# A change to a kernel

A Trainium2 kernel in raw Bass. Each change is traced through the code before it is run; then its result is given, and at the end why.

## The inputs

From the reference program:

~~~python
kernel_name = 'mk_early_fusion_embed_d1_tok_img768_r4_56ce98'
~~~

The reference program's inputs, by name, type and shape:

~~~text
x: float32 [8, 3, 96, 96]
x_txt: int32 [8, 128]
mask_BS_i1_0: int32 [8, 128]
L0_tok_conv_w: float32 [192, 3, 16, 16]
L0_tok_conv_b: float32 [192]
L0_tok_pos_table: float32 [1024, 192]
L0_txt_emb_word: float32 [8000, 192]
L0_txt_emb_pos: float32 [1024, 192]
L0_txt_emb_ln_s: float32 [192]
L0_txt_emb_ln_b: float32 [192]
L0_txt_Wq: float32 [4, 192, 192]
L0_txt_bq: float32 [4, 192]
L0_txt_Wk: float32 [4, 192, 192]
L0_txt_bk: float32 [4, 192]
L0_txt_Wv: float32 [4, 192, 192]
L0_txt_bv: float32 [4, 192]
L0_txt_Wo: float32 [4, 192, 192]
L0_txt_bo: float32 [4, 192]
L0_txt_ln1_s: float32 [4, 192]
L0_txt_ln1_b: float32 [4, 192]
L0_txt_W1: float32 [4, 192, 768]
L0_txt_b1: float32 [4, 768]
L0_txt_W2: float32 [4, 768, 192]
L0_txt_b2: float32 [4, 192]
L0_txt_ln2_s: float32 [4, 192]
L0_txt_ln2_b: float32 [4, 192]
L0_attn_w_q: float32 [192, 192]
L0_attn_w_k: float32 [192, 192]
L0_attn_w_v: float32 [192, 192]
L0_attn_w_o: float32 [192, 192]
L0_attn_b_o: float32 [192]
L0_ffn_in_weight: float32 [768, 192]
L0_ffn_in_bias: float32 [768]
L0_ffn_out_weight: float32 [768, 192]
~~~

## The kernel

This version passes the check below. Parts that the changes do not touch are left out, as marked.

~~~python
from contextlib import ExitStack
import numpy as np
import concourse.bass as bass
from concourse import mybir
F32 = mybir.dt.float32
F32R = mybir.dt.float32r
I32 = mybir.dt.int32
U32 = mybir.dt.uint32
ALU = mybir.AluOpType
ACT = mybir.ActivationFunctionType
AX_X = mybir.AxisListType.X
B, T, D, H, HD, L, FF = 8, 128, 192, 12, 16, 4, 768
IMG_SIDE, PATCH, CH = 96, 16, 3
NI = (IMG_SIDE // PATCH) ** 2
N = NI + T
NH = N // 2
KT, KD = 2, 96
HG, R, PADH = 3, 4, 32
QKP = HG * R * PADH
FC = FF // 128
PW = CH * PATCH * PATCH
PC = PW // 128
IT, IP = 4, 2 * NI
PAIRS = B // 2
STEPS = L * PAIRS
W = 64
VA = HD + 1
SCALE = 0.25
MASKED = -1e30
PADKEYS = W
EPS_TXT, EPS_JOINT = 1e-12, 1e-5
VOCAB = 8000
TS = 6
JG, JR = 4, 3
JS = 2 * JG
def program(nc, a_, out):
    ctx = ExitStack()
    with ctx:
        def sb(name, shape, dt=F32):
            return ctx.enter_context(nc.sbuf_tensor(name, shape, dt))
        def sem(name):
            return ctx.enter_context(nc.semaphore(name))
        def sems(name, n):
            return [sem(f"{name}{i}") for i in range(n)]
        joined = nc.dram_tensor("joined", (B, N, D), F32, kind="Internal").ap()
        qkv_dram = [nc.dram_tensor(f"{n}_dram", (B, N * D), F32, kind="Internal").ap() for n in "qkv"]
# ... lines 47 to 52 left out
        wo = sb("wo", [KD + 1, KT, D])
        w1 = sb("w1", [KD + 1, KT, FF])
        w2 = sb("w2", [128, FC, D])
# ... lines 56 to 77 left out
        hid = sb("hid", [128, STEPS + PAIRS, 2, D])
        free = hid[:].rearrange("p s u d -> p (s u d)")
        def borrowed(slot, n):
            return free[:, slot * 2 * D:slot * 2 * D + n]
# ... lines 82 to 86 left out
        hT = sb("hT", [KD + 1, KT, 2 * T])
# ... lines 88 to 92 left out
        va = sb("va", [128, 2, H, VA])
# ... lines 94 to 100 left out
        aT = sb("aT", [KD + 1, KT, 2 * T])
# ... lines 102 to 106 left out
        h1b = sb("h1b", [128, 2, D])
# ... lines 108 to 136 left out
        jn1 = sb("jn1", [NH, 2, D])
        jx1T = h1T[:, :, 0:2 * NH]
        jf = f[:, :, 0:2 * NH]
        jout = sb("jout", [NH, 2, D])
        bank = [ctx.enter_context(nc.psum_tensor(f"bank{i}", [128, 512], F32)) for i in range(8)]
        S_BANK, T_BANK, O_BANK, M_BANK = bank[0:2], bank[2:4], bank[4], bank[5:8]
        UP_AT, QK_AT = (0, 1, 2), (0, 1, 2)
        JUP_AT, JQ_AT, JK_AT = (1, 0), (2, 1), (0, 2)
        s_ids, s_embtab, s_mask, s_patches, s_conv, s_const = (sem(f"s_{n}_loaded") for n in (
            "ids", "embtab", "mask", "patches", "conv", "const"))
        s_jw = sem("s_joint_weights_loaded")
        s_words = sems("s_words_loaded", PAIRS)
        dma_w = {n: sem(f"s_dma_{n}") for n in ("wqkv", "wo", "ln1", "w1", "w2", "ln2")}
# ... lines 150 to 159 left out
        s_pair_in, s_hT_ps, s_hT = sem("s_pair_in"), sem("s_hT_psum"), sem("s_hT")
        s_qk_ps, s_kh, s_qk = sem("s_qk_psum"), sem("s_qk_high"), sem("s_qk_split")
        def qk(s, hg):
            return HG * s + hg + 1
        s_v_ps, s_va = sem("s_v_psum"), sem("s_va")
        s_score, s_masked, s_max, s_centred, s_prob, s_pT_ps, s_pT, s_pv = (sem(f"s_{n}") for n in (
            "score", "masked", "max", "centred", "prob", "pT_psum", "pT", "pv"))
        def group(s, i):
            return TS * s + i + 1
        s_norm = sems("s_norm", 3)
        s_att, s_aT_ps, s_aT, s_wo_ps = sem("s_att"), sem("s_aT_psum"), sem("s_aT"), sem("s_wo_psum")
        s_z = sems("s_z", 2)
        s_st, s_mv, s_ve, s_rs = sems("s_stats", 2), sems("s_mean_var", 2), sems("s_var_eps", 2), sems("s_rstd", 2)
        s_scl = sems("s_scaled", 2)
        s_h1, s_h1b, s_h1T_ps, s_h1T = sem("s_h1"), sem("s_h1_with_bias"), sem("s_h1T_psum"), sem("s_h1T")
        s_up, s_gelu, s_down = sems("s_up_psum", 3), sems("s_gelu", 3), sem("s_down_psum")
# ... lines 176 to 179 left out
        def sixth(n, i):
            return 6 * n + i + 1
# ... lines 182 to 189 left out
        def half_of(b, c):
            return 2 * b + c + 1
        def nth(b, i):
            return JS * b + i + 1
# ... lines 194 to 213 left out
            def load(name, l):
                if name == "w2":
                    sp.dma_start(w2[:], a_["w2"][bass.ds(l, 1)].rearrange("o (c p) d -> p (o c) d", p=128)).then_inc(dma_w[name], 16)
                    sp.dma_start(b2[:], a_["b2"][bass.ds(l, 1), :].partition_broadcast(128).rearrange("p o d -> p (o d)")).then_inc(dma_w[name], 16)
                elif name in ("ln1", "ln2"):
                    src = a_[name][bass.ds(l, 1)].rearrange("o a d -> (o a) d").partition_broadcast(128)
                    sp.dma_start({"ln1": ln1, "ln2": ln2}[name][:], src).then_inc(dma_w[name], 16)
                else:
                    dst = {"wqkv": wqkv, "wo": wo, "w1": w1}[name]
                    sp.dma_start(dst[:], a_[name][bass.ds(l, 1)].rearrange("o p k d -> (o p) k d")).then_inc(dma_w[name], 16)
# ... lines 224 to 243 left out
            def to_joined(p):
                sp.wait_ge(s_hid, STEPS + p + 1)
                for b in (2 * p, 2 * p + 1):
                    sp.dma_start(joined[b, NI:N], hid[:, STEPS + p, b % 2, :]).then_inc(s_img_stored, 16)
                sp.wait_ge(s_img_stored, 16 * (2 + 2 * p + 2))
                for b in (2 * p, 2 * p + 1):
                    sp.dma_start(x[:, b], joined[b].rearrange("(p u) d -> p u d", u=2)).then_inc(s_x, 16)
                sp.wait_ge(s_x, 32 * p + 32)
            def store_qkv(p):
                for u in range(2):
                    for j in range(3):
                        sp.wait_ge(s_qkv_sb, sixth(p, 3 * u + j))
                        sp.dma_start(qkv_dram[j][2 * p + u].rearrange("(p c) -> p c", c=2 * D),
                                     qkv[3 * u + j][:].rearrange("p u d -> p (u d)")).then_inc(s_qkv_stored[3 * u + j], 16)
            def load_heads(b):
                for j in range(3):
                    src = qkv_dram[j][bass.ds(b, 1), :].rearrange("o (h p c) -> p (o h) c", h=H, c=2 * HD)
                    sp.dma_start(raw[j].rearrange("p h u d -> p h (u d)"), src).then_inc(s_heads[j], 16)
# ... lines 262 to 275 left out
            def next_heads(b):
                sp.wait_ge(j_qdup, b + 1)
                sp.wait_ge(j_kdup, b + 1)
                sp.wait_ge(j_va, b + 1)
                load_heads(b + 1)
# ... lines 281 to 290 left out
        def _(pool):
# ... lines 292 to 309 left out
            for p in range(PAIRS):
                pool.wait_ge(s_e[2], p + 1)
                g.tensor_scalar(e_var[:, 2 * p:2 * p + 2], e_mv[:, 2 * p:2 * p + 2, 1], EPS_TXT, None, ALU.add).then_inc(s_evar, 1)
                pool.wait_ge(s_evar, p + 1)
                g.tensor_tensor(e_rstd[:, 2 * p:2 * p + 2], e_var[:, 2 * p:2 * p + 2], neg_half[:, 0:2], ALU.pow).then_inc(s_erstd, 1)
            g.memset(zeros[:], 0.0)
            g.memset(jva[:], 1.0).then_inc(s_pset, 1)
            def stage(s):
                pool.wait_ge(s_hid, s + 1)
                if not isinstance(s, int) or s > 0:
                    pool.wait_ge(s_hT_ps, s)
                g.tensor_copy(pair_in[:], hid[:, bass.ds(s, 1), :, :].rearrange("p o u d -> p (o u) d")).then_inc(s_pair_in, 1)
            def rstd(which, done):
                pool.wait_ge(s_mv[which], done)
                g.tensor_tensor(ve[which][:], mv[which][:, :, 1], eps[:, 0, :], ALU.add).then_inc(s_ve[which], 1)
                pool.wait_ge(s_ve[which], done)
                g.tensor_tensor(rs[which][:], ve[which][:], neg_half[:, 0:2], ALU.pow).then_inc(s_rs[which], 1)
            def centre_steps(s, lo, hi):
                for i in range(lo, hi):
                    u, hg = i // HG, i % HG
                    pool.wait_ge(s_max, group(s, i))
                    m = mx[:, u, R * hg:R * hg + R].unsqueeze(2).to_broadcast([128, R, T])
                    g.tensor_tensor(ps[i][:], ps[i][:], m, ALU.subtract).then_inc(s_centred, 1)
            def with_bias(y):
                pool.wait_ge(s_h1, y + 1)
                pool.wait_ge(ok_w["w2"], y + 1)
                pool.wait_ge(s_z[1], y + 1)
                g.tensor_tensor(h1b[:], h1[:], b2[:].unsqueeze(1).to_broadcast([128, 2, D]), ALU.add).then_inc(s_h1b, 1)
            def step(s, first=False, second=False, last=False):
                centre_steps(s, 2, 4)
                if not first:
                    rstd(0, s)
                centre_steps(s, 4, 5)
                if not first and not second:
                    rstd(1, s - 1)
                if not first:
                    with_bias(s - 1)
                centre_steps(s, 5, TS)
                if not last:
                    centre_steps(s + 1, 0, 2)
                if not last and (not isinstance(s, int) or s + 2 < STEPS):
                    stage(s + 2)
            stage(0)
            stage(1)
# ... lines 354 to 359 left out
            def x_rstd(p):
                for u in range(2):
                    pool.wait_ge(s_xmv[u], p + 1)
                    g.tensor_tensor(xve[u][:], xmv[u][:, :, 1], eps[0:NH, 1, :], ALU.add).then_inc(s_xve[u], 1)
                    pool.wait_ge(s_xve[u], p + 1)
                    g.tensor_tensor(xrs[u][:], xve[u][:], neg_half[0:NH, 0:2], ALU.pow).then_inc(s_xrs[u], 1)
# ... lines 366 to 376 left out
            def doubled(b, first):
                for j, (pad, done, used) in enumerate(((qpad, j_qdup, j_qT_ps), (kpad, j_kdup, j_kT_ps))):
                    pool.wait_ge(s_heads[j], 16 * b + 16)
                    if not first:
                        pool.wait_ge(used, 2 * b)
                    for u in range(2):
                        twice = raw[j][:, :, u, :].unsqueeze(2).to_broadcast([NH, H, 2, HD])
                        i = g.tensor_tensor(pad[:, u], twice, zeros[:].unsqueeze(1).unsqueeze(1).to_broadcast([NH, H, 2, HD]), ALU.add)
                    i.then_inc(done, 1)
            def values(b, first):
                pool.wait_ge(s_heads[2], 16 * b + 16)
                if not first:
                    pool.wait_ge(j_pv, JS * b)
                g.tensor_tensor(jva[:, :, :, 0:HD].rearrange("p u h d -> p h u d"), raw[2],
                                zeros[:].unsqueeze(1).unsqueeze(1).to_broadcast([NH, H, 2, HD]), ALU.add).then_inc(j_va, 1)
            def j_rstd(y):
                pool.wait_ge(j_mv, y + 1)
                g.tensor_tensor(xve[0][:], xmv[0][:, :, 1], eps[0:NH, 1, :], ALU.add).then_inc(j_ve, 1)
                pool.wait_ge(j_ve, y + 1)
                g.tensor_tensor(xrs[0][:], xve[0][:], neg_half[0:NH, 0:2], ALU.pow).then_inc(j_rs, 1)
# ... lines 397 to 406 left out
        @block.scalar
        def _(act):
            a = nc.scalar
            def qk_high(s, hg, first):
                act.wait_ge(s_qk_ps, qk(s, hg))
                if not first:
                    act.wait_ge(s_score, group(s - 1, HG + hg))
                ps_ = M_BANK[QK_AT[hg]]
                a.activation(q_hi[:, hg, :], ps_[:, 0:2 * T], ACT.Copy)
                for r in range(R):
                    rows_ = slice(PADH * r, PADH * r + PADH)
                    i = a.activation(k_hi[rows_, hg, :, r, :], ps_[rows_, 2 * T:4 * T].rearrange("p (u t) -> p u t", u=2), ACT.Copy)
                i.then_inc(s_kh, 1)
            def values(s, first):
                act.wait_ge(s_v_ps, s + 1)
                if not first:
                    act.wait_ge(s_pv, group(s - 1, TS - 1))
                a.activation(va[:, :, :, 0:HD], M_BANK[0][:, 0:2 * D].rearrange("p (u h d) -> p u h d", u=2, h=H), ACT.Copy).then_inc(s_va, 1)
            def transposed_attention(y, first):
                act.wait_ge(s_aT_ps, y + 1)
                if not first:
                    act.wait_ge(s_wo_ps, y)
                a.activation(aT[0:KD, :, :], M_BANK[1][0:KD, :].rearrange("p (k t) -> p k t", k=KT), ACT.Copy).then_inc(s_aT, 1)
            def gelu(y, c, first=False):
                act.wait_ge(s_up[c], y + 1)
                if c == 0 and not first:
                    act.wait_ge(s_down, y)
                a.activation(f[:, 2 * c:2 * c + 2, :], M_BANK[UP_AT[c]][:, :].rearrange("p (c t) -> p c t", c=2), ACT.Gelu).then_inc(s_gelu[c], 1)
            def prob(s, i):
                act.wait_ge(s_centred, group(s, i))
                a.activation(ps[i][:], ps[i][:], ACT.Exp, scale=SCALE).then_inc(s_prob, 1)
            def prob_T(s, i, first):
                act.wait_ge(s_pT_ps, group(s, i))
                if i >= 2:
                    act.wait_ge(s_pv, group(s, i - 2))
                elif not first:
                    act.wait_ge(s_pv, group(s - 1, i + TS - 2))
                a.activation(pT[i % 2][:], T_BANK[i % 2][:, :].rearrange("p (r t) -> p r t", r=R), ACT.Copy).then_inc(s_pT, 1)
            def step(s, first, second=False, last=False):
                if not first:
                    transposed_attention(s - 1, second)
                prob(s, 1)
                prob_T(s, 0, first)
                prob(s, 2)
                prob_T(s, 1, first)
                prob(s, 3)
                prob_T(s, 2, first)
                prob(s, 4)
                prob_T(s, 3, first)
                prob(s, 5)
                if not first:
                    gelu(s - 1, 0, second)
                prob_T(s, 4, first)
                if not first:
                    gelu(s - 1, 1)
                if not last:
                    qk_high(s + 1, 0, False)
                prob_T(s, 5, first)
                if not first:
                    gelu(s - 1, 2)
                if not last:
                    qk_high(s + 1, 1, False)
                    prob(s + 1, 0)
                    qk_high(s + 1, 2, False)
                    values(s + 1, False)
            act.wait_ge(s_vset, 1)
            act.wait_ge(s_pset, 1)
            for hg in range(HG):
# ... lines 475 to 483 left out
            def qkv_out(p, lo, hi, first=False):
                for i in range(lo, hi):
                    act.wait_ge(s_qkv_ps, sixth(p, i))
                    if not first:
                        act.wait_ge(s_qkv_stored[i], 16 * p)
                    a.activation(qkv[i][:], bank[2 + i % 3][0:NH, 0:2 * D].rearrange("p (h d) -> p h d", h=2), ACT.Copy).then_inc(s_qkv_sb, 1)
            qkv_out(0, 0, 6, True)
            qkv_out(1, 0, 3)
# ... lines 492 to 496 left out
            def j_transposed_attention(y, first):
                act.wait_ge(j_aT_ps, y + 1)
                if not first:
                    act.wait_ge(j_wo_ps, y)
                a.activation(jaT[0:KD, :, :], M_BANK[2][0:KD, 0:4 * NH].rearrange("p (k t) -> p k t", k=KT), ACT.Copy).then_inc(j_aT, 1)
            def j_q_high(b, first):
                for c in range(2):
                    act.wait_ge(j_qT_ps, half_of(b, c))
                    if c == 0 and not first:
                        act.wait_ge(j_score, nth(b - 1, JS - 1))
                    a.activation(jq_hi[:, 2 * c:2 * c + 2, :], M_BANK[JQ_AT[c]][0:JR * PADH, 0:4 * NH].rearrange("p (g t) -> p g t", g=2),
                                 ACT.Copy).then_inc(j_qh, 1)
            def j_k_high(b, c):
                act.wait_ge(j_kT_ps, half_of(b, c))
                for r in range(JR):
                    rows_ = slice(PADH * r, PADH * r + PADH)
                    i = a.activation(jk_hi[rows_, 2 * c:2 * c + 2, r, :], M_BANK[JK_AT[c]][rows_, 0:4 * NH].rearrange("p (g t) -> p g t", g=2), ACT.Copy)
                i.then_inc(j_kh, 1)
            def j_prob(b, i):
                act.wait_ge(j_centred, nth(b, i))
                a.activation(jps[i % 4], jps[i % 4], ACT.Exp, scale=SCALE).then_inc(j_prob_s, 1)
            def j_prob_T(b, i, first):
                act.wait_ge(j_pT_ps, nth(b, i))
                if i >= 2 or not first:
                    act.wait_ge(j_pv, JS * b + i - 1)
                a.activation(jpT[i % 2], T_BANK[i % 2][0:NH, 0:JR * 2 * NH].rearrange("p (r k t) -> p r k t", r=JR, k=2), ACT.Copy).then_inc(j_pT, 1)
            def j_gelu_of(y, c, first=False):
                act.wait_ge(j_up[c], y + 1)
                if c == 0 and not first:
                    act.wait_ge(j_down, y)
                a.activation(jf[:, 3 * c:3 * c + 3, :], M_BANK[JUP_AT[c]][:, 0:6 * NH].rearrange("p (c t) -> p c t", c=3), ACT.Gelu).then_inc(j_gelu[c], 1)
# ... lines 528 to 570 left out
        def _(dve):
# ... lines 572 to 612 left out
            for c in range(2):
                dve.wait_ge(s_img_ps[c], 1)
                v.tensor_tensor(img[:, 2 * c:2 * c + 2, :], bank[c][0:IP, 0:2 * D].rearrange("p (c d) -> p c d", c=2),
                                img_pos[:].unsqueeze(1).to_broadcast([IP, 2, D]), ALU.add).then_inc(s_img[c], 1)
            def hT_copy(s, first):
                dve.wait_ge(s_hT_ps, s + 1)
                if not first:
                    dve.wait_ge(s_v_ps, s)
                v.tensor_copy(hT[0:KD, :, :], M_BANK[2][0:KD, :].rearrange("p (k t) -> p k t", k=KT)).then_inc(s_hT, 1)
            def qk_split(s, hg):
                ps_ = M_BANK[QK_AT[hg]]
                dve.wait_ge(s_kh, qk(s, hg))
                v.scalar_tensor_tensor(qT[:, hg, :], q_hi[:, hg, :].bitcast(F32), low_rows[:, 0:1], ps_[:, 0:2 * T], ALU.mult, ALU.add)
                for r in range(R):
                    rows_ = slice(PADH * r, PADH * r + PADH)
                    i = v.tensor_tensor(k_lo[rows_, hg, :, r, :], ps_[rows_, 2 * T:4 * T].rearrange("p (u t) -> p u t", u=2),
                                        k_hi[rows_, hg, :, r, :].bitcast(F32), ALU.subtract)
                i.then_inc(s_qk, 1)
            def mask_and_max(s, i, first):
                u, hg = i // HG, i % HG
                dve.wait_ge(s_score, group(s, i))
                if not first:
                    dve.wait_ge(s_pT_ps, group(s - 1, i))
                m = mask[:, bass.ds(s, 1), u, :].to_broadcast([128, R, T])
                v.tensor_tensor(ps[i][:], S_BANK[i % 2][:, :].rearrange("p (r t) -> p r t", r=R), m, ALU.add).then_inc(s_masked, 1)
                dve.wait_ge(s_masked, group(s, i))
                v.tensor_reduce(mx[:, u, R * hg:R * hg + R], ps[i][:], AX_X, ALU.max).then_inc(s_max, 1)
            def padded_keys(s):
                dve.wait_ge(s_max, group(s, TS - 1))
                v.tensor_scalar(pad_sum[:], mx[:], 0.5 * MASKED, float(PADKEYS), ALU.is_lt, ALU.mult).then_inc(s_norm[0], 1)
            def normalise(s, first):
                dve.wait_ge(s_norm[0], s + 1)
                dve.wait_ge(s_pv, group(s, TS - 1))
                o = O_BANK[:, 0:2 * H * VA].rearrange("p (u h d) -> p u h d", u=2, h=H)
                v.tensor_tensor(den[:], o[:, :, :, HD], pad_sum[:], ALU.add).then_inc(s_norm[1], 1)
                dve.wait_ge(s_norm[1], s + 1)
                v.reciprocal(rden[:], den[:]).then_inc(s_norm[2], 1)
# ... lines 650 to 652 left out
                v.tensor_tensor(att[:].rearrange("p u (h d) -> p (u h) d", h=H),
                                O_BANK[:, 0:2 * H * VA].rearrange("p (u h d) -> p (u h) d", u=2, h=H)[:, :, 0:HD],
                                rden[:].rearrange("p u h -> p (u h)").unsqueeze(2).to_broadcast([128, 2 * H, HD]), ALU.mult).then_inc(s_att, 1)
            def residual_stats(w, y, ps_, other):
                z = (z1, z2)[w]
                i = v.tensor_tensor(z[:], ps_[:, 0:2 * D].rearrange("p (u d) -> p u d", u=2), other, ALU.add)
                i.then_inc(s_z[w], 1)
                dve.wait_ge(s_z[w], y + 1 + w)
                for u in range(2):
                    i = v.bn_stats(st[w][:, u, :], z[:, u, :])
                i.then_inc(s_st[w], 1)
                dve.wait_ge(s_st[w], y + 1)
                v.memset(tick[:], 0.0)
                for u in range(2):
                    i = v.bn_aggr(mv[w][:, u, :], st[w][:, u, :])
                i.then_inc(s_mv[w], 1)
            def centred_and_scaled(w, y, ln):
                z, n_ = (z1, z2)[w], (n1, n2)[w]
                dve.wait_ge(s_mv[w], y + 1)
                dve.wait_ge(ok_w[("ln1", "ln2")[w]], y + 1)
                for u in range(2):
                    i = v.scalar_tensor_tensor(n_[:, u, :], z[:, u, :], mv[w][:, u, 0:1], ln[:, 0, :], ALU.subtract, ALU.mult)
                i.then_inc(s_scl[w], 1)
            def divided_and_shifted(w, y, ln, dst, done):
                n_ = (n1, n2)[w]
                dve.wait_ge(s_scl[w], y + 1)
                dve.wait_ge(s_rs[w], y + 1)
                for u in range(2):
                    i = v.scalar_tensor_tensor(dst(u), n_[:, u, :], rs[w][:, u:u + 1], ln[:, 1, :], ALU.mult, ALU.add)
                i.then_inc(done, 1)
            def first_sum(y):
                dve.wait_ge(s_wo_ps, y + 1)
                residual_stats(0, y, M_BANK[0], hid[:, bass.ds(y, 1), :, :].rearrange("p o u d -> p (o u) d"))
            def first_norm(y, first):
                centred_and_scaled(0, y, ln1)
                if not first:
                    dve.wait_ge(s_h1T_ps, y)
                    dve.wait_ge(s_h1b, y)
                divided_and_shifted(0, y, ln1, lambda u: h1[:, u, :], s_h1)
            def h1T_copy(y, first):
                dve.wait_ge(s_h1T_ps, y + 1)
                if not first:
                    dve.wait_ge(s_up[2], y)
                v.tensor_copy(h1T[0:KD, :, :], M_BANK[1][0:KD, :].rearrange("p (k t) -> p k t", k=KT)).then_inc(s_h1T, 1)
            def second_sum(y):
                dve.wait_ge(s_down, y + 1)
                dve.wait_ge(s_h1b, y + 1)
                residual_stats(1, y, M_BANK[2], h1b[:])
            def second_norm(y):
                centred_and_scaled(1, y, ln2)
                divided_and_shifted(1, y, ln2, lambda u: hid[:, bass.ds(y + PAIRS, 1), u, :].rearrange("p o d -> p (o d)"), s_hid)
            def step(s, first, second=False, last=False):
                mask_and_max(s, 2, first)
                mask_and_max(s, 3, first)
                if not first:
                    first_sum(s - 1)
                    first_norm(s - 1, second)
                mask_and_max(s, 4, first)
                if not first and not second:
                    second_sum(s - 2)
                if not first:
                    h1T_copy(s - 1, second)
                mask_and_max(s, 5, first)
                padded_keys(s)
                if not first and not second:
                    second_norm(s - 2)
                if not last:
                    hT_copy(s + 1, False)
                    qk_split(s + 1, 0)
                    mask_and_max(s + 1, 0, False)
                    qk_split(s + 1, 1)
                else:
                    for u in range(2):
                        x_stats(u, u, 0)
                normalise(s, first)
                if not last:
                    mask_and_max(s + 1, 1, False)
                    qk_split(s + 1, 2)
            def x_stats(u, b, n):
                for h in range(2):
                    i = v.bn_stats(xst[u][:, h, :], x[:, bass.ds(b, 1), h, :].rearrange("p o d -> p (o d)"))
                i.then_inc(s_xst[u], 1)
                dve.wait_ge(s_xst[u], n + 1)
                v.memset(tick[:], 0.0)
                for h in range(2):
                    i = v.bn_aggr(xmv[u][:, h, :], xst[u][:, h, :])
                i.then_inc(s_xmv[u], 1)
            def x_apply(u, b, n, first):
                dve.wait_ge(s_xmv[u], n + 1)
                dve.wait_ge(s_xrs[u], n + 1)
                if not first:
                    dve.wait_ge(s_xT_ps[u], n)
                for h in range(2):
                    i = v.tensor_scalar(xn[u][:, h, :], x[:, bass.ds(b, 1), h, :].rearrange("p o d -> p (o d)"),
                                        xmv[u][:, h, 0:1], xrs[u][:, h:h + 1], ALU.subtract, ALU.mult)
                i.then_inc(s_xn[u], 1)
            def x_T(u, n, first):
                dve.wait_ge(s_xT_ps[u], n + 1)
                if not first:
                    dve.wait_ge(s_qkv_ps, sixth(n - 1, 3 * u + 2))
                v.tensor_copy(xT[u][:], bank[u][0:KD, 0:4 * NH].rearrange("p (k t) -> p k t", k=KT)).then_inc(s_xT[u], 1)
            def x_pair(n):
                for u in range(2):
                    dve.wait_ge(s_x, 32 * n + 32)
                    x_stats(u, 2 * n + u, n)
                for u in range(2):
                    x_apply(u, 2 * n + u, n, False)
                for u in range(2):
                    x_T(u, n, False)
            hT_copy(0, True)
            for hg in range(HG):
                qk_split(0, hg)
                if hg < 2:
                    mask_and_max(0, hg, True)
            step(0, True)
            step(1, False, second=True)
            with dve.Fori(2, STEPS - 1) as s:
                step(s, False)
            dve.wait_ge(s_x, 32)
            step(STEPS - 1, False, last=True)
# ... lines 773 to 792 left out
            def j_q_split(b):
                for c in range(2):
                    dve.wait_ge(j_qh, half_of(b, c))
                    v.scalar_tensor_tensor(jqT[:, 2 * c:2 * c + 2, :], jq_hi[:, 2 * c:2 * c + 2, :].bitcast(F32), low_rows[0:JR * PADH, 0:1],
                                           M_BANK[JQ_AT[c]][0:JR * PADH, 0:4 * NH].rearrange("p (g t) -> p g t", g=2), ALU.mult, ALU.add).then_inc(j_qT, 1)
            def j_k_split(b, c):
                dve.wait_ge(j_kh, half_of(b, c))
                for r in range(JR):
                    rows_ = slice(PADH * r, PADH * r + PADH)
                    i = v.tensor_tensor(jk_lo[rows_, 2 * c:2 * c + 2, r, :], M_BANK[JK_AT[c]][rows_, 0:4 * NH].rearrange("p (g t) -> p g t", g=2),
                                        jk_hi[rows_, 2 * c:2 * c + 2, r, :].bitcast(F32), ALU.subtract)
                i.then_inc(j_kl, 1)
            def j_centre(b, i, first):
                dve.wait_ge(j_score, nth(b, i))
                s_ = S_BANK[i % 2][0:NH, 0:JR * 2 * NH].rearrange("p (r t) -> p r t", r=JR)
                v.tensor_reduce(jmx[:, i, :], s_, AX_X, ALU.max).then_inc(j_max, 1)
                dve.wait_ge(j_max, JS * b + i + 1)
                if i >= 4:
                    dve.wait_ge(j_pT_ps, nth(b, i - 4))
                elif not first:
                    dve.wait_ge(j_pT_ps, nth(b - 1, i + JS - 4))
                v.tensor_tensor(jps[i % 4], s_, jmx[:, i, :].unsqueeze(2).to_broadcast([NH, JR, 2 * NH]), ALU.subtract).then_inc(j_centred, 1)
# ... lines 815 to 838 left out
            def j_norm(y, first):
                dve.wait_ge(j_mv, y + 1)
                dve.wait_ge(j_rs, y + 1)
                if not first:
                    dve.wait_ge(j_x1T_ps, y)
                for h in range(2):
                    i = v.tensor_scalar(jn1[:, h, :], jz1[:, h, :], xmv[0][:, h, 0:1], xrs[0][:, h:h + 1], ALU.subtract, ALU.mult)
                i.then_inc(j_n1, 1)
            def j_x1T_copy(y, first):
                dve.wait_ge(j_x1T_ps, y + 1)
                if not first:
                    dve.wait_ge(j_up[1], y)
                v.tensor_copy(jx1T[0:KD, :, :], M_BANK[2][0:KD, 0:4 * NH].rearrange("p (k t) -> p k t", k=KT)).then_inc(j_x1T, 1)
            def j_second_sum(y, first):
                dve.wait_ge(j_down, y + 1)
                if not first:
                    dve.wait_ge(s_stored, 16 * y)
                v.tensor_tensor(jout[:], M_BANK[1][0:NH, 0:2 * D].rearrange("p (h d) -> p h d", h=2), jz1[:], ALU.add).then_inc(j_out, 1)
# ... lines 857 to 895 left out
        def _(pe):
# ... lines 897 to 908 left out
            def transposed(src, dst, n, done):
                for k in range(KT):
                    for u in range(2):
                        i = t.transpose(dst[0:KD, (2 * k + u) * n:(2 * k + u + 1) * n], src[:, u, k * KD:(k + 1) * KD], ident[0:n, 0:n])
                i.then_inc(done, 1)
            def kdim(k):
                return KD + k
            def project_in(s, y=None):
                pe.wait_ge(s_pair_in, s + 1)
                if y is not None:
                    pe.wait_ge(s_z[1], y + 2)
                transposed(pair_in, M_BANK[2], T, s_hT_ps)
            def project_qk(s, hg, y=None):
                if hg == 0:
                    pe.wait_ge(s_hT, s + 1)
                    pe.wait_ge(ok_w["wqkv"], s + 1)
                if y is not None:
                    pe.wait_ge(s_gelu[hg], y + 1)
                for j in range(2):
                    c = j * QKP + hg * 128
                    for k in range(KT):
                        i = t.matmul(M_BANK[QK_AT[hg]][:, j * 2 * T:(j + 1) * 2 * T], wqkv[0:kdim(k), k, c:c + 128],
                                     hT[0:kdim(k), k, :], start=(k == 0), stop=(k == 1))
                i.then_inc(s_qk_ps, 1)
            def project_v(s):
                pe.wait_ge(s_qk, qk(s, 0))
                for u in range(2):
                    for k in range(KT):
                        i = t.matmul(M_BANK[0][:, u * D:(u + 1) * D], hT[0:kdim(k), k, u * T:(u + 1) * T],
                                     wqkv[0:kdim(k), k, 2 * QKP:2 * QKP + D], start=(k == 0), stop=(k == 1))
                i.then_inc(s_v_ps, 1)
            def score(s, i, first):
                u, hg = i // HG, i % HG
                if u == 0:
                    pe.wait_ge(s_qk, qk(s, hg))
                if i >= 2:
                    pe.wait_ge(s_masked, group(s, i - 2))
                elif not first:
                    pe.wait_ge(s_masked, group(s - 1, i + TS - 2))
                for part, keys in enumerate((k_hi, k_lo)):
                    m = t.matmul(S_BANK[i % 2][:, :], qT[:, hg, u * T:(u + 1) * T], keys[:, hg, u, :, :].rearrange("p r t -> p (r t)"),
                                 start=(part == 0), stop=(part == 1))
                m.then_inc(s_score, 1)
            def transpose_probs(s, i):
                pe.wait_ge(s_prob, group(s, i))
                for r in range(R):
                    m = t.transpose(T_BANK[i % 2][:, r * T:(r + 1) * T], ps[i][:, r, :], ident[:])
                m.then_inc(s_pT_ps, 1)
            def weigh(s, i, first):
                u, hg = i // HG, i % HG
                if i == 0:
                    pe.wait_ge(s_va, s + 1)
                    if not first:
                        pe.wait_ge(s_att, s)
                pe.wait_ge(s_pT, group(s, i))
                for r in range(R):
                    h = R * hg + r
                    m = t.matmul(O_BANK[:, (u * H + h) * VA:(u * H + h + 1) * VA], pT[i % 2][:, r, :], va[:, u, h, :], start=True, stop=True)
                m.then_inc(s_pv, 1)
            def transpose_attention(y, last=False):
                pe.wait_ge(s_att, y + 1)
                if not last:
                    pe.wait_ge(s_qk, qk(y + 1, 1))
                transposed(att, M_BANK[1], T, s_aT_ps)
            def project_out(y, last=False):
                pe.wait_ge(s_aT, y + 1)
                pe.wait_ge(ok_w["wo"], y + 1)
                if not last:
                    pe.wait_ge(s_va, y + 2)
                for u in range(2):
                    for k in range(KT):
                        i = t.matmul(M_BANK[0][:, u * D:(u + 1) * D], aT[0:kdim(k), k, u * T:(u + 1) * T], wo[0:kdim(k), k, :],
                                     start=(k == 0), stop=(k == 1))
                i.then_inc(s_wo_ps, 1)
            def mlp_in(y):
                pe.wait_ge(s_h1, y + 1)
                transposed(h1, M_BANK[1], T, s_h1T_ps)
            def mlp_up(y, c):
                if c == 2:
                    pe.wait_ge(s_z[1], y + 1)
                if c == 0:
                    pe.wait_ge(s_h1T, y + 1)
                    pe.wait_ge(ok_w["w1"], y + 1)
                for q in range(2):
                    m = 2 * c + q
                    for k in range(KT):
                        i = t.matmul(M_BANK[UP_AT[c]][:, q * 2 * T:(q + 1) * 2 * T], w1[0:kdim(k), k, m * 128:(m + 1) * 128],
                                     h1T[0:kdim(k), k, :], start=(k == 0), stop=(k == 1))
                i.then_inc(s_up[c], 1)
            def mlp_down(y, u):
                if u == 0:
                    for c in range(3):
                        pe.wait_ge(s_gelu[c], y + 1)
                    pe.wait_ge(ok_w["w2"], y + 1)
                    if isinstance(y, int) and y >= STEPS - 2:
                        pass
                    else:
                        pe.wait_ge(s_qk, qk(y + 2, 2))
                for c in range(FC):
                    i = t.matmul(M_BANK[2][:, u * D:(u + 1) * D], f[:, c, u * T:(u + 1) * T], w2[:, c, :], start=(c == 0), stop=(c == FC - 1))
                if u == 1:
                    i.then_inc(s_down, 1)
            def step(s, first=False, second=False, last=False):
                y = None if first else s - 1
                z = None if first or second else s - 2
                score(s, 2, first)
                if y is not None:
                    transpose_attention(y)
                transpose_probs(s, 0)
                score(s, 3, first)
                if y is not None:
                    project_out(y)
                weigh(s, 0, first)
                transpose_probs(s, 1)
                score(s, 4, first)
                if z is not None:
                    mlp_down(z, 0)
                weigh(s, 1, first)
                transpose_probs(s, 2)
                score(s, 5, first)
                if z is not None:
                    mlp_down(z, 1)
                weigh(s, 2, first)
                if y is not None:
                    mlp_in(y)
                transpose_probs(s, 3)
                weigh(s, 3, first)
                if y is not None:
                    mlp_up(y, 0)
                if not last:
                    project_in(s + 1, z)
                transpose_probs(s, 4)
                if y is not None:
                    mlp_up(y, 1)
                if not last:
                    project_qk(s + 1, 0, y)
                weigh(s, 4, first)
                transpose_probs(s, 5)
                if y is not None:
                    mlp_up(y, 2)
                if not last:
                    project_qk(s + 1, 1, y)
                    score(s + 1, 0, False)
                weigh(s, 5, first)
                if not last:
                    project_qk(s + 1, 2, y)
                    score(s + 1, 1, False)
                    project_v(s + 1)
            project_in(0)
            for hg in range(HG):
                project_qk(0, hg)
            score(0, 0, True)
            score(0, 1, True)
            project_v(0)
# ... lines 1063 to 1067 left out
            def j_transpose(n, u, first):
                pe.wait_ge(s_xn[u], n + 1)
                if first:
                    pe.wait_ge(s_masked, group(STEPS - 1, TS - 2 + u))
                transposed(xn[u], bank[u], NH, s_xT_ps[u])
            def j_project(n, u, first):
                pe.wait_ge(s_xT[u], n + 1)
                if first and u == 0:
                    pe.wait_ge(s_pT, group(STEPS - 1, TS - 1))
                    pe.wait_ge(s_att, STEPS)
                for j in range(3):
                    if not (first and u == 0):
                        pe.wait_ge(s_qkv_sb, 6 * n + 3 * u + j - 2)
                    for h in range(2):
                        for k in range(KT):
                            i = t.matmul(bank[2 + j][0:NH, h * D:(h + 1) * D], xT[u][:, k, h * NH:(h + 1) * NH],
                                         jwqkv[:, k, j * D:(j + 1) * D], start=(k == 0), stop=(k == 1))
                    i.then_inc(s_qkv_ps, 1)
            pe.wait_ge(s_jw, 64)
            for u in range(2):
                j_transpose(0, u, True)
            transpose_attention(STEPS - 1, last=True)
            j_project(0, 0, True)
            project_out(STEPS - 1, last=True)
            for u in range(2):
                mlp_down(STEPS - 2, u)
            j_project(0, 1, True)
            mlp_in(STEPS - 1)
# ... lines 1096 to 1109 left out
            pe.wait_ge(s_qkv_sb, 6 * PAIRS)
            pe.wait_ge(s_z[1], STEPS + 1)
            pe.wait_ge(s_xT[0], PAIRS)
            pe.wait_ge(s_xT[1], PAIRS)
            def j_queries(b, y=None):
                pe.wait_ge(j_qdup, b + 1)
                for c in range(2):
                    if c == 1 and y is not None:
                        pe.wait_ge(j_gelu[0], y + 1)
                    split_heads(qpad, c, M_BANK[JQ_AT[c]], j_qT_ps)
            def j_keys(b, y=None):
                pe.wait_ge(j_kdup, b + 1)
                for c in range(2):
                    if c == 1:
                        pe.wait_ge(j_qT, half_of(b, 0))
                    elif y is not None:
                        pe.wait_ge(j_gelu[1], y + 1)
                    split_heads(kpad, c, M_BANK[JK_AT[c]], j_kT_ps)
            def split_heads(pad, c, dst, done):
                for g in range(2):
                    for h in range(2):
                        h0 = JR * (2 * c + g)
                        i = t.transpose(dst[0:JR * PADH, (2 * g + h) * NH:(2 * g + h + 1) * NH],
                                        pad[:, h, h0:h0 + JR].rearrange("p r c d -> p (r c d)"), ident[0:NH, 0:NH])
                i.then_inc(done, 1)
            def j_transpose_attention(y, last=False):
                pe.wait_ge(j_att, y + 1)
                if not last:
                    pe.wait_ge(j_kl, half_of(y + 1, 1))
                transposed(jatt, M_BANK[2], NH, j_aT_ps)
            def j_project_out(y):
                pe.wait_ge(j_aT, y + 1)
                for h in range(2):
                    for k in range(KT):
                        i = t.matmul(M_BANK[0][0:NH, h * D:(h + 1) * D], jaT[0:kdim(k), k, h * NH:(h + 1) * NH], jwo[0:kdim(k), k, :],
                                     start=(k == 0), stop=(k == 1))
                i.then_inc(j_wo_ps, 1)
            def j_mlp_in(y):
                pe.wait_ge(j_n1, y + 1)
                transposed(jn1, M_BANK[2], NH, j_x1T_ps)
# ... lines 1150 to 1183 left out
            def j_transpose_probs(b, i):
                pe.wait_ge(j_prob_s, nth(b, i))
                for r in range(JR):
                    for k in range(2):
                        m = t.transpose(T_BANK[i % 2][0:NH, (2 * r + k) * NH:(2 * r + k + 1) * NH], jps[i % 4][:, r, k * NH:(k + 1) * NH], ident[0:NH, 0:NH])
                m.then_inc(j_pT_ps, 1)
# ... lines 1190 to 1262 left out
def kernel(**inputs):
# ... lines 1264 to 1266 left out
    def tiles(w, bias=None):
        o = np.zeros((KD + 1, KT, w.shape[1]), w.dtype)
        o[0:KD] = w.reshape(KT, KD, -1).transpose(1, 0, 2)
        if bias is not None:
            o[KD, 1] = bias
        return o
    def heads(w):
        o = w.reshape(w.shape[:-1] + (H, HD))
        return np.concatenate([o, o], -1).reshape(w.shape[:-1] + (QKP,))
    def txt(n):
        return g["L0_txt_" + n]
# ... lines 1278 to 1294 left out
        "wo": np.stack([tiles(txt("Wo")[l], txt("bo")[l]) for l in range(L)]),
# ... lines 1296 to 1307 left out
    aps = {k[3:]: nc.dram_tensor(k, v.shape, mybir.dt.from_np(v.dtype), kind="ExternalInput").ap() for k, v in arrays.items()}
    out = nc.dram_tensor("out", (B, N, D), F32, kind="ExternalOutput").ap()
# ... lines 1310 to 1313 left out
~~~

## The check

Each version is built for the chip and then run in the instruction-level simulator with its race detector on. The run must end, and the outputs must be finite and agree with the reference within bounds. A version can fail by a data race, a semaphore race, a deadlock, NaN or inf, wrong values, a read of memory that it has not written, or a refusal by the build. The simulator fills memory that was never written with NaN and refuses most reads of bytes that still belong to an earlier tile. The race detector takes semaphore waits and drains, with what follows from them, as order. Queue order serves between TensorE's matmuls and transposes, except in the row-tile case below; on another engine it does not order a compute instruction's write after an earlier compute instruction's read, whatever the distance. It also counts as data races, when nothing orders them, two engines on one PSUM bank and 32-partition quadrant, reads included; two matmuls from different row tiles of one tiling mode into one bank and quadrant; and two Pool instructions in which different Q7 cores both read or both write the same 16 partitions, the cores being counted from each operand's start partition. A wait on an engine's compute instruction covers its earlier compute instructions. Most reads of SBUF or PSUM bytes last written under another tensor's name are refused, padding included.

## Change 1, to the kernel above

~~~diff
--- before.py
+++ after.py
@@ -140,7 +140,7 @@
         jout = sb("jout", [NH, 2, D])
         bank = [ctx.enter_context(nc.psum_tensor(f"bank{i}", [128, 512], F32)) for i in range(8)]
         S_BANK, T_BANK, O_BANK, M_BANK = bank[0:2], bank[2:4], bank[4], bank[5:8]
-        UP_AT, QK_AT = (0, 1, 2), (0, 1, 2)
+        UP_AT, QK_AT = (0, 2, 1), (1, 0, 0)
         JUP_AT, JQ_AT, JK_AT = (1, 0), (2, 1), (0, 2)
         s_ids, s_embtab, s_mask, s_patches, s_conv, s_const = (sem(f"s_{n}_loaded") for n in (
             "ids", "embtab", "mask", "patches", "conv", "const"))
@@ -326,7 +326,7 @@
                 g.tensor_tensor(rs[which][:], ve[which][:], neg_half[:, 0:2], ALU.pow).then_inc(s_rs[which], 1)
             def centre_steps(s, lo, hi):
                 for i in range(lo, hi):
-                    u, hg = i // HG, i % HG
+                    hg, u = i // 2, i % 2
                     pool.wait_ge(s_max, group(s, i))
                     m = mx[:, u, R * hg:R * hg + R].unsqueeze(2).to_broadcast([128, R, T])
                     g.tensor_tensor(ps[i][:], ps[i][:], m, ALU.subtract).then_inc(s_centred, 1)
@@ -342,9 +342,9 @@
                 centre_steps(s, 4, 5)
                 if not first and not second:
                     rstd(1, s - 1)
+                centre_steps(s, 5, TS)
                 if not first:
                     with_bias(s - 1)
-                centre_steps(s, 5, TS)
                 if not last:
                     centre_steps(s + 1, 0, 2)
                 if not last and (not isinstance(s, int) or s + 2 < STEPS):
@@ -410,7 +410,7 @@
             def qk_high(s, hg, first):
                 act.wait_ge(s_qk_ps, qk(s, hg))
                 if not first:
-                    act.wait_ge(s_score, group(s - 1, HG + hg))
+                    act.wait_ge(s_score, group(s - 1, 2 * hg + 1))
                 ps_ = M_BANK[QK_AT[hg]]
                 a.activation(q_hi[:, hg, :], ps_[:, 0:2 * T], ACT.Copy)
                 for r in range(R):
@@ -421,7 +421,7 @@
                 act.wait_ge(s_v_ps, s + 1)
                 if not first:
                     act.wait_ge(s_pv, group(s - 1, TS - 1))
-                a.activation(va[:, :, :, 0:HD], M_BANK[0][:, 0:2 * D].rearrange("p (u h d) -> p u h d", u=2, h=H), ACT.Copy).then_inc(s_va, 1)
+                a.activation(va[:, :, :, 0:HD], M_BANK[2][:, 0:2 * D].rearrange("p (u h d) -> p u h d", u=2, h=H), ACT.Copy).then_inc(s_va, 1)
             def transposed_attention(y, first):
                 act.wait_ge(s_aT_ps, y + 1)
                 if not first:
@@ -456,16 +456,17 @@
                 prob(s, 5)
                 if not first:
                     gelu(s - 1, 0, second)
+                if not last:
+                    qk_high(s + 1, 0, False)
                 prob_T(s, 4, first)
                 if not first:
                     gelu(s - 1, 1)
                 if not last:
-                    qk_high(s + 1, 0, False)
+                    qk_high(s + 1, 1, False)
                 prob_T(s, 5, first)
                 if not first:
                     gelu(s - 1, 2)
                 if not last:
-                    qk_high(s + 1, 1, False)
                     prob(s + 1, 0)
                     qk_high(s + 1, 2, False)
                     values(s + 1, False)
@@ -629,7 +630,7 @@
                                         k_hi[rows_, hg, :, r, :].bitcast(F32), ALU.subtract)
                 i.then_inc(s_qk, 1)
             def mask_and_max(s, i, first):
-                u, hg = i // HG, i % HG
+                hg, u = i // 2, i % 2
                 dve.wait_ge(s_score, group(s, i))
                 if not first:
                     dve.wait_ge(s_pT_ps, group(s - 1, i))
@@ -682,7 +683,7 @@
                 i.then_inc(done, 1)
             def first_sum(y):
                 dve.wait_ge(s_wo_ps, y + 1)
-                residual_stats(0, y, M_BANK[0], hid[:, bass.ds(y, 1), :, :].rearrange("p o u d -> p (o u) d"))
+                residual_stats(0, y, M_BANK[2], hid[:, bass.ds(y, 1), :, :].rearrange("p o u d -> p (o u) d"))
             def first_norm(y, first):
                 centred_and_scaled(0, y, ln1)
                 if not first:
@@ -697,7 +698,7 @@
             def second_sum(y):
                 dve.wait_ge(s_down, y + 1)
                 dve.wait_ge(s_h1b, y + 1)
-                residual_stats(1, y, M_BANK[2], h1b[:])
+                residual_stats(1, y, M_BANK[0], h1b[:])
             def second_norm(y):
                 centred_and_scaled(1, y, ln2)
                 divided_and_shifted(1, y, ln2, lambda u: hid[:, bass.ds(y + PAIRS, 1), u, :].rearrange("p o d -> p (o d)"), s_hid)
@@ -712,12 +713,13 @@
                     second_sum(s - 2)
                 if not first:
                     h1T_copy(s - 1, second)
+                if not last:
+                    hT_copy(s + 1, False)
                 mask_and_max(s, 5, first)
                 padded_keys(s)
                 if not first and not second:
                     second_norm(s - 2)
                 if not last:
-                    hT_copy(s + 1, False)
                     qk_split(s + 1, 0)
                     mask_and_max(s + 1, 0, False)
                     qk_split(s + 1, 1)
@@ -762,8 +764,8 @@
             hT_copy(0, True)
             for hg in range(HG):
                 qk_split(0, hg)
-                if hg < 2:
-                    mask_and_max(0, hg, True)
+            mask_and_max(0, 0, True)
+            mask_and_max(0, 1, True)
             step(0, True)
             step(1, False, second=True)
             with dve.Fori(2, STEPS - 1) as s:
@@ -916,29 +918,34 @@
             def project_in(s, y=None):
                 pe.wait_ge(s_pair_in, s + 1)
                 if y is not None:
-                    pe.wait_ge(s_z[1], y + 2)
+                    pe.wait_ge(s_z[0], y + 1)
                 transposed(pair_in, M_BANK[2], T, s_hT_ps)
             def project_qk(s, hg, y=None):
                 if hg == 0:
                     pe.wait_ge(s_hT, s + 1)
                     pe.wait_ge(ok_w["wqkv"], s + 1)
-                if y is not None:
-                    pe.wait_ge(s_gelu[hg], y + 1)
+                if hg == 0 and y is not None:
+                    pe.wait_ge(s_h1T, y + 1)
+                if hg == 1 and y is not None:
+                    pe.wait_ge(s_gelu[0], y + 1)
+                if hg == 2:
+                    pe.wait_ge(s_qk, qk(s, 1))
                 for j in range(2):
                     c = j * QKP + hg * 128
                     for k in range(KT):
                         i = t.matmul(M_BANK[QK_AT[hg]][:, j * 2 * T:(j + 1) * 2 * T], wqkv[0:kdim(k), k, c:c + 128],
                                      hT[0:kdim(k), k, :], start=(k == 0), stop=(k == 1))
                 i.then_inc(s_qk_ps, 1)
-            def project_v(s):
-                pe.wait_ge(s_qk, qk(s, 0))
+            def project_v(s, y=None):
+                if y is not None:
+                    pe.wait_ge(s_gelu[1], y + 1)
                 for u in range(2):
                     for k in range(KT):
-                        i = t.matmul(M_BANK[0][:, u * D:(u + 1) * D], hT[0:kdim(k), k, u * T:(u + 1) * T],
+                        i = t.matmul(M_BANK[2][:, u * D:(u + 1) * D], hT[0:kdim(k), k, u * T:(u + 1) * T],
                                      wqkv[0:kdim(k), k, 2 * QKP:2 * QKP + D], start=(k == 0), stop=(k == 1))
                 i.then_inc(s_v_ps, 1)
             def score(s, i, first):
-                u, hg = i // HG, i % HG
+                hg, u = i // 2, i % 2
                 if u == 0:
                     pe.wait_ge(s_qk, qk(s, hg))
                 if i >= 2:
@@ -955,7 +962,7 @@
                     m = t.transpose(T_BANK[i % 2][:, r * T:(r + 1) * T], ps[i][:, r, :], ident[:])
                 m.then_inc(s_pT_ps, 1)
             def weigh(s, i, first):
-                u, hg = i // HG, i % HG
+                hg, u = i // 2, i % 2
                 if i == 0:
                     pe.wait_ge(s_va, s + 1)
                     if not first:
@@ -968,7 +975,10 @@
             def transpose_attention(y, last=False):
                 pe.wait_ge(s_att, y + 1)
                 if not last:
-                    pe.wait_ge(s_qk, qk(y + 1, 1))
+                    if not isinstance(y, int) or y > 0:
+                        pe.wait_ge(s_gelu[2], y)
+                    else:
+                        pe.wait_ge(s_qk, qk(1, 0))
                 transposed(att, M_BANK[1], T, s_aT_ps)
             def project_out(y, last=False):
                 pe.wait_ge(s_aT, y + 1)
@@ -977,18 +987,21 @@
                     pe.wait_ge(s_va, y + 2)
                 for u in range(2):
                     for k in range(KT):
-                        i = t.matmul(M_BANK[0][:, u * D:(u + 1) * D], aT[0:kdim(k), k, u * T:(u + 1) * T], wo[0:kdim(k), k, :],
+                        i = t.matmul(M_BANK[2][:, u * D:(u + 1) * D], aT[0:kdim(k), k, u * T:(u + 1) * T], wo[0:kdim(k), k, :],
                                      start=(k == 0), stop=(k == 1))
                 i.then_inc(s_wo_ps, 1)
             def mlp_in(y):
                 pe.wait_ge(s_h1, y + 1)
                 transposed(h1, M_BANK[1], T, s_h1T_ps)
-            def mlp_up(y, c):
-                if c == 2:
-                    pe.wait_ge(s_z[1], y + 1)
+            def mlp_up(y, c, s=None):
                 if c == 0:
                     pe.wait_ge(s_h1T, y + 1)
                     pe.wait_ge(ok_w["w1"], y + 1)
+                    pe.wait_ge(s_z[1], y + 1)
+                if c == 1 and s is not None:
+                    pe.wait_ge(s_hT, s + 1)
+                if c == 2 and s is not None:
+                    pe.wait_ge(s_qk, qk(s, 0))
                 for q in range(2):
                     m = 2 * c + q
                     for k in range(KT):
@@ -1005,7 +1018,7 @@
                     else:
                         pe.wait_ge(s_qk, qk(y + 2, 2))
                 for c in range(FC):
-                    i = t.matmul(M_BANK[2][:, u * D:(u + 1) * D], f[:, c, u * T:(u + 1) * T], w2[:, c, :], start=(c == 0), stop=(c == FC - 1))
+                    i = t.matmul(M_BANK[0][:, u * D:(u + 1) * D], f[:, c, u * T:(u + 1) * T], w2[:, c, :], start=(c == 0), stop=(c == FC - 1))
                 if u == 1:
                     i.then_inc(s_down, 1)
             def step(s, first=False, second=False, last=False):
@@ -1031,29 +1044,30 @@
                 weigh(s, 2, first)
                 if y is not None:
                     mlp_in(y)
+                if not last:
+                    project_in(s + 1, y)
                 transpose_probs(s, 3)
                 weigh(s, 3, first)
+                nxt = None if last else s + 1
                 if y is not None:
                     mlp_up(y, 0)
                 if not last:
-                    project_in(s + 1, z)
+                    project_qk(s + 1, 0, y)
                 transpose_probs(s, 4)
                 if y is not None:
-                    mlp_up(y, 1)
-                if not last:
-                    project_qk(s + 1, 0, y)
+                    mlp_up(y, 1, nxt)
                 weigh(s, 4, first)
+                if not last:
+                    project_qk(s + 1, 1, y)
+                    score(s + 1, 0, False)
                 transpose_probs(s, 5)
                 if y is not None:
-                    mlp_up(y, 2)
-                if not last:
-                    project_qk(s + 1, 1, y)
-                    score(s + 1, 0, False)
+                    mlp_up(y, 2, nxt)
                 weigh(s, 5, first)
                 if not last:
+                    score(s + 1, 1, False)
                     project_qk(s + 1, 2, y)
-                    score(s + 1, 1, False)
-                    project_v(s + 1)
+                    project_v(s + 1, y)
             project_in(0)
             for hg in range(HG):
                 project_qk(0, hg)
~~~

### Trace

1. Hunks in order.
- `UP_AT` becomes (0,2,1), `QK_AT` (1,0,0): banks M0, M1, M2 = bank[5], bank[6], bank[7].
- Pool `centre_steps`, DVE `mask_and_max`, PE `score` and `weigh`: `hg, u = i // 2, i % 2`.
- Pool `step`: `centre_steps(s, 5, TS)` before `with_bias`.
- ACT `qk_high`: `s_score` wait becomes `group(s-1, 2*hg+1)`.
- ACT `values` and DVE `first_sum` read M2; `second_sum` reads M0.
- ACT `step`: `qk_high(s+1,0)` and `(s+1,1)` earlier.
- DVE `step`: `hT_copy(s+1)` earlier. DVE prologue: three splits, then two masks.
- PE: new waits in `project_in`, `project_qk`, `project_v`, `transpose_attention`, `mlp_up`; `project_v` and `project_out` write M2; `mlp_down` writes M0; `step` reordered.

2. Index map. i=0..5 gives (hg,u) = (0,0),(0,1),(1,0),(1,1),(2,0),(2,1) in all four functions. The last score reading head group hg is i=2hg+1, which matches `qk_high`. `score` waits `s_qk` at i=0,2,4, the first use of each group. Consistent.

3. Prologue. PE: `project_in(0)` M2, qk0 M1, qk1 M0, qk2 M0 after `s_qk >= 2`, score 0, score 1, `project_v(0)` M2. DVE splits 0,1,2 need only `s_kh`; the ACT prologue body (lines 475 to 483) is left out. Scores 0 and 1 with first=True wait no `s_masked`. `project_v(0)` overwrites M2, read by `hT_copy(0)`; `project_qk` hg 0 waited `s_hT >= 1`. Closed.

4. M2 in a middle step s, y=s-1. Sequence: `project_out(y)`, `project_in(s+1)`, `mlp_up(y,1)`, `project_v(s+1)`.
- `project_out(y)` waits `s_va >= y+2`: `values(s)` has read.
- `project_in` waits `s_z[0] >= y+1`; `residual_stats` w=0 counts `y+1`, so `first_sum(y)` has read.
- `mlp_up(y,1,nxt)` waits `s_hT >= nxt+1`, the count of `hT_copy(s+1)`.
- `project_v` waits `s_gelu[1] >= y+1`.
- Step 0 (y None): `project_in(1)` overwrites M2 with only `s_pair_in`. Has `values(0)` read? `weigh(0,0)` earlier waits `s_va >= 1`. `project_v(1)` follows the `s_hT >= 2` wait of `project_qk(1,0)`. All ordered.

5. M0. Sequence: `mlp_down(z)`, `mlp_up(y,0)`, qk1, qk2. `mlp_down(z,0)` waits `s_qk >= qk(z+2,2)`, split of step s. `mlp_up(y,0)` waits `s_z[1] >= y+1`; `second_sum(z)` brings it to z+2 = y+1. qk1 waits `s_gelu[0]`, qk2 waits `qk(s+1,1)`. At s=1 there is no `mlp_down`; `mlp_up(0,0)` needs split(1,2), and `score(1,4)` waited `qk(1,2)`. At s=0, qk1(1) needs split(0,2): `score(0,4)`. Each split waits `s_kh`, so ACT's read precedes DVE's.

6. M1. Sequence: `transpose_attention(y)`, `mlp_in(y)`, qk0(s+1), `mlp_up(y,2)`. The first waits `s_gelu[2] >= y`, that is gelu(y-1,2); for y=0, `qk(1,0)`=4. `mlp_in` follows `project_out`'s `s_aT` wait. qk0 waits `s_h1T >= y+1`; `mlp_up(y,2)` waits `qk(s+1,0)`.

7. SBUF overwrites moved earlier. `hT_copy(s+1)` waits `s_hT_ps`, from a PE instruction later than every reader of `hT` for s, and `s_v_ps >= s+1`. `qk_split(s+1,hg)` overwrites `qT`, `k_lo` behind `s_kh`, behind the score wait of step 2. `f` in `gelu(y,0)` waits `s_down >= y`. `mask_and_max(s+1,0)` rewrites `mx[:,0,0:4]`, read by Pool centre(s,0) and by `padded_keys(s)`. It waits `s_pT_ps`, which follows centre. Against `padded_keys(s)`: it waits `s_score` group(s+1,0), then `s_masked`, its own engine's later instruction, which covers earlier ones. `mask_and_max(s+1,1)` writes `mx[:,1,0:4]` under the same two waits.

8. Deadlock, steady state, run by hand. PE `project_in(s+1)` needs `stage(s+1)`, issued at the end of Pool step s-1, and `first_sum(y)`. DVE `hT_copy(s+1)` sits before `mask_and_max(s,5)`; PE reaches `project_in` through `transpose_probs(s,2)`, `weigh(s,2)`, `mlp_in(y)`, needing centre 2, masks to 3 and `first_norm`: none needs mask 5. `mlp_down(z,0)` needs gelus from the previous step. Then tp3, `weigh(s,3)` needs `prob_T(s,3)`, after `prob(s,4)`, needing mask 4: done. `mlp_up(y,0)` needs `second_sum`, `h1T_copy`: done. ACT `prob(s,5)` needs mask 5 then centre 5: available after `hT_copy`. gelu0, `qk_high(s+1,0)`, tp4, `mlp_up(y,1)`, `weigh(s,4)` (prob_T 4), qk1 (gelu0), `score(s+1,0)` needs split 0. DVE reaches it through `second_norm(s-2)`, needing `rstd(1,s-1)`, before centre 5 on Pool. `second_sum(s-2)` needs `with_bias(s-2)`, from Pool step s-1. ACT gelu1, `qk_high(s+1,1)`, `prob_T(s,5)` after tp5. DVE mask(s+1,0), split 1, `normalise` waits pv 5. PE `mlp_up(y,2)`, `weigh(s,5)`, `score(s+1,1)`, qk2, `project_v`. ACT gelu2, `prob(s+1,0)` needs Pool centre(s+1,0) after `with_bias(y)` (`s_h1`, `s_z[1]`: met). Pool then waits mask(s+1,1), after `normalise`. No cycle. The `ok_w` increments and weight reloads are left out.

9. Last step s=31 (STEPS=32), y=30, nxt None. `mlp_up(30,1)` writes M2 with no `s_hT` wait and no `project_in` before it. Has `first_sum(30)` read M2? `mlp_in(30)` waited `s_h1 >= 31`, a later DVE instruction. `mlp_up(30,2)` on M1 follows `s_h1T >= 31` in c=0. Closed.

10. Epilogue. `bank[2+j]` are banks 2 to 4, `bank[u]` 0 and 1, none of the M banks.
- `transpose_attention(31, last=True)` writes M1 waiting only `s_att >= 32`. M1 now holds `mlp_up(30,2)`, read by gelu(30,2), which ACT issues after `prob_T(31,5)`. `s_att >= 32` follows `s_pv` group(31,5), which follows `prob_T(31,5)` only. In the passing code M1 was read by gelu(30,1), issued before `prob_T(31,5)` and thus covered.
- Does an earlier PE wait cover gelu(30,2)? `weigh(31,5)`: `s_pT`, earlier on ACT. `s_jw`: DMA. `j_transpose`: `s_xn[u]` from `x_apply`, whose printed waits are `s_xmv`, `s_xrs` (Pool `x_rstd`, waiting `s_xmv`); `s_masked`. On DVE before that: `second_sum(29)` implies gelu(29,·) only. The DVE epilogue (773 to 792) is left out; `second_sum(30)` cannot come before `x_apply(·,0)`, since it needs `mlp_down(30)`, which PE issues after `j_transpose`. `s_x >= 32` needs `s_hid >= 33`, an old step. The printed waits on `s_gelu[2]` are in `mlp_down(y,0)` and in the `not last` branch of `transpose_attention`; the branch is skipped and `mlp_down(30,0)` comes later.
- So the TensorE write to bank[6] and ScalarE's gelu(30,2) read of it are unordered. The Trainium skill, "PSUM — Partial Sum Buffer", states that two engines on one bank and quadrant collide without arbitration.

11. Remaining. `project_out(31)` writes M2, read by gelu(30,1), covered through `prob_T(31,5)`. `mlp_down(30,0)` writes M0 after all three `s_gelu` waits. PE lines 1096 to 1109 are left out.

12. Forecast. The loop closes on all three banks with no cycle in the printed lines. The missing order in step 10 is structural, holds on every schedule, and is met at the first M-bank write of the epilogue. The expected failure is a data race on M1 between `transpose_attention(STEPS - 1, last=True)` and gelu(30,2).

Verdict before the run: it fails with a data race (chance of passing: 6 in 100).

### Result

The version failed with a data race.

~~~text
PsumBankConflict: PSUM bank conflict (core 0): PE WRITE(bank6) and the earlier Activation READ(bank6) both use PSUM bank 6, partitions 0-31, and nothing orders them: the earlier instruction is Activation instruction #508 and engine PE is only synchronized with Activation instructions through #507.
Prior Instruction I-871 : ACT Activation wait:S[s_up_psum2]>=15 out=[dt.float32@f_set+1024:[[1536, 128], [1, 512]]] in=[dt.float32@bank6_set:[[512, 128], [1, 512]], 0, 1, 0] func=ActivationFunctionType.Gelu  update:S[s_gelu2]++1
Current Instruction I-2958 :  PE Matmult wait:S[s_att]>=16 out=[dt.float32@bank6_set:[[512, 96], [1, 128]]] in=[dt.float32@ident_set:[[128, 128], [1, 128]], dt.float32@att_set:[[384, 128], [1, 96]]] start_tensor_calc=True stop_tensor_calc=True is_transpose=True tile_size=(128, 128) tile_position=(0, 0) 
~~~

## Trying a fix

Step 10 found this fault. Its M1 is the message's bank6; `STEPS` is 16, so `s_att>=16` belongs to PE's `transpose_attention(15, last=True)`. Activation #508, waiting `s_up_psum2>=15`, is gelu(14,2). The last branch needs `s_gelu[2] >= 15`; PE is synchronized only through #507.

~~~diff
--- before.py
+++ after.py
@@ -980,4 +980,6 @@
                     else:
                         pe.wait_ge(s_qk, qk(1, 0))
+                else:
+                    pe.wait_ge(s_gelu[2], y)
                 transposed(att, M_BANK[1], T, s_aT_ps)
             def project_out(y, last=False):
~~~

The new wait counts gelu(14,2) before PE writes bank 6. It cannot deadlock: `mlp_up(14,2)` is already issued, and that gelu needs nothing later. `project_out(15)` and `mlp_down(14,0)` have cover, and `s_z[1] >= STEPS + 1` covers the final bank 5 read. The remaining risk is a second fault in the left-out epilogue lines 1096 to 1109 or 773 to 792, which likely keep an order that suits the new banks. Chance of passing: 87 in 100.

The patched version passed the check.

The pass confirms that the missing order was the wait on `s_gelu[2]`, and that the printed and left-out epilogue lines hold with the new banks in the simulator; the patched version was not run on a chip. The patch cures the fault and keeps the whole change. It holds the last `transpose_attention`, and the TensorE instructions queued behind it, until `gelu(14, 2)` has completed. The forecast's remark on the left-out epilogue was a guess.

## Why change 1 failed

The rule, as the check states and applies it: two engines on one PSUM bank and quadrant need an order that follows from semaphore waits or drains. A wait on an engine's compute instruction covers the instruction it counts, that engine's earlier compute instructions, and what those had waited for, but not that engine's later ones.

Before the change `UP_AT` put chunk 1 in `M_BANK[1]`. Its reader `gelu(14, 1)` comes before `prob_T(15, 5)`, which the `s_att` wait reaches, so the call with `last=True` needed no further wait.

A chip is exposed too (not run): the Trainium skill, "PSUM — Partial Sum Buffer", states that such overlap is not arbitrated, raises a collision error and mostly gives colliding readers wrong data.

The trace in hindsight. Step 10 decided it, with the right bank, cause and pair of calls, apart from the step numbers.

Step 9 is false in "STEPS=32": `PAIRS` = 8 // 2 = 4, so `STEPS` = 4 × 4 = 16, the last step is s = 15 with y = 14, and "`s_h1 >= 31`" and "`s_h1T >= 31`" should read 15. Steps 10 and 11 carry the error: "`s_att >= 32`" is 16, "gelu(30,2)" is gelu(14,2), "`transpose_attention(31`" is 15, "`second_sum(29)`" is 13, "`s_hid >= 33`" is 17. Step 12 repeats "gelu(30,2)". The ordering arguments survive the renumbering.

Step 8 understates one need: "needing centre 2" should be centre 3, since `weigh(s, 2)` waits for `prob_T(s, 2)`, which ScalarE issues after `prob(s, 3)`. Centre 3 does not need mask 5 either, so no cycle follows.

Steps 3, 8, 10 and 11 passed over left-out lines. The message shows that none of them ordered gelu(14,2) before the transpose, and the pass of the patched version shows no second fault behind it. The trace named none.

To carry over. When PSUM banks are reassigned in a pipelined loop, recheck the epilogue calls that skip waits through a `last` flag: find the bank's new final reader and confirm that a remaining wait reaches that instruction, not just the one before it on that engine.
